# A change to a kernel

A Trainium2 kernel in raw Bass. Each change is traced through the code before it is run; then its result is given, and at the end why.

## The inputs

From the reference program:

~~~python
kernel_name = 'mk_xattn_seq_d2_seqx_r4_294ca2'
~~~

The reference program's inputs, by name, type and shape:

~~~text
x: float32 [16, 112, 320]
ctx_768: float32 [16, 375, 192]
L0_xattn_Wq: float32 [320, 320]
L0_xattn_Wk: float32 [192, 320]
L0_xattn_Wv: float32 [192, 320]
L0_xattn_Wq_ca: float32 [4, 320]
L0_xattn_Wk_ca: float32 [192, 320]
L0_xattn_Wv_ca: float32 [192, 320]
L0_xattn_Wout: float32 [320, 320]
L0_xattn_b_out: float32 [320]
L1_xattn_Wq: float32 [320, 320]
L1_xattn_Wk: float32 [192, 320]
L1_xattn_Wv: float32 [192, 320]
L1_xattn_Wo: float32 [320, 320]
L1_xattn_bo: float32 [320]
~~~

## The kernel

This version passes the check below. Parts that the changes do not touch are left out, as marked.

~~~python
from contextlib import ExitStack
import concourse.bass as bass
from concourse import mybir
F32 = mybir.dt.float32
F32R = mybir.dt.float32r
ALU = mybir.AluOpType
ACT = mybir.ActivationFunctionType
AX = mybir.AxisListType.X
B, SQ, HID = 16, 112, 320
SK, CAD, NTOK = 375, 192, 4
SKE = SK - NTOK
SKP = SK + 1
H0, D0 = 8, 40
H1, D1 = 20, 16
KC, NKC = 125, 3
P = 128
SCALE0 = float(D0) ** -0.5
SCALE1 = float(D1) ** -0.5
KV_COLS = 1344
W_K0, W_K1, W_V0, W_V1 = 0, 320, 704, 1024
C_KV = 0
C_WQ0 = 2 * KV_COLS
C_WQ1 = C_WQ0 + 3 * HID
C_WO1 = C_WQ1 + 3 * HID
C_WO0 = C_WO1 + 3 * HID
C_ALL = C_WO0 + 3 * HID
# ... lines 27 to 32 left out
MT_BUFS = 4
UNITS = [
    ([("V1_0", -1)], [("q1T_0", -1)], [("V1_1", -1)], [("W2", 1), ("PV2", 0)]),
    ([("q1T_1", -1), ("V1_2", -1)], [("q1T_2", -1)], [("q0", 1)], [("N1a", -2), ("K1_0", 0)]),
    ([("K1_1", 0)], [("S3", 0)], [("N1b", -2), ("S2_0", 1)], [("S2_1", 1)]),
    ([("K1_2", 0)], [("K0_0", 1)], [("hn1T", -2)], [("K0_1", 1)]),
    ([("K0_2", 1)], [("N0", 0), ("p3T", 0)], [("out1", -2)], [("q0T_0", 1)]),
    ([("hn0T", 0)], [("V0_0", 1), ("q0T_1", 1)], [("out0", 0)], [("T2_0", 1)]),
# ... lines 41 to 48 stand in the diff
            if 0 <= t + off < B and not (off == 1 and t < 0)]
ORDER = [(name, 0) for name in FIRST_UNITS] + [
    u for t in ITERATIONS for i in range(SLOTS) for phase in PHASES for u in units_of(t, i, phase)]
AT = {u: n for n, u in enumerate(ORDER)}
# ... lines 53 to 67 left out
def scored_at(t, i, before=0):
# ... lines 69 to 73 left out
def xattn_kernel(nc, xT, xpad, ctxT, caS, caT, w_all, w_ca, wqT, bd96, consts, bias, out):
    g_rows = nc.dram_tensor("g_rows", [B, 3, 32, HID], F32, kind="Internal").ap()
    with ExitStack() as ctx:
        def sb(name, shape, dt=F32):
            return ctx.enter_context(nc.sbuf_tensor(name, shape, dt))
        def sem(name):
            return ctx.enter_context(nc.semaphore(name))
        WH = sb("WH", [P, C_ALL], F32R)
        WL = sb("WL", [P, C_ALL], F32R)
        arena = sb("arena", [P, 4928])
        stage = sb("stage", [P, 4, NKC, SKP])
        PT = arena[:, 0:2688].rearrange("p (s k n) -> p s k n", s=2, k=NKC)
# ... lines 86 to 89 left out
        k0_stack = sb("k0_stack", [P, H0, SKP], F32R)
        k1_stack = [sb(f"k1_stack{i}", [P, H1 // 2, SKP], F32R) for i in range(2)]
        v0 = sb("v0", [P, NKC, H0 * 64])
        v1 = [sb(f"v1_{i}", [P, NKC, H1 * 32]) for i in range(2)]
        ctx_raw = sb("ctx_raw", [P, 2, SKP])
        ctx_hi = [sb(f"ctx_hi{i}", [P, 2, SKP], F32R) for i in range(2)]
        ctx_lo = [sb(f"ctx_lo{i}", [P, SKP], F32R) for i in range(2)]
        x_raw = sb("x_raw", [P, 3, SQ])
# ... lines 98 to 101 left out
        q1T = sb("q1T", [P, H1 // 2, 2, SQ], F32R)
        odd_rows = sb("odd_rows", [P, 1])
# ... lines 104 to 115 left out
        caT_sb = sb("caT_sb", [P, 2, B * NTOK])
        gst = sb("gst", [96, HID], F32R)
        ca_raw = sb("ca_raw", [96, SQ])
        ca_st = sb("ca_st", [96, SQ], F32R)
# ... lines 120 to 126 left out
        mask3 = cst[:, 136:160].rearrange("p (c h) -> p c h", c=3)
# ... lines 128 to 134 left out
        p3 = sb("p3", [SQ, H0, NTOK])
        p3w = sb("p3w", [SQ, 3, H0 * NTOK])
        p3T = sb("p3T", [96, SQ], F32R)
        negmax3 = sb("negmax3", [SQ, H0])
# ... lines 139 to 163 stand in the diff
        bankX = [ctx.enter_context(nc.psum_tensor(f"bankX{i}", [P, 512], F32)) for i in range(2)]
# ... lines 165 to 171 stand in the diff
        bias_loaded = sem("bias_loaded")
        const_loaded = sem("const_loaded")
        w_rounded = sem("w_rounded")
        w_split = sem("w_split")
        zeroed = sem("zeroed")
        q1T_zeroed = sem("q1T_zeroed")
        q1T_cleared = sem("q1T_cleared")
        q1T_rounded = sem("q1T_rounded")
        v_cleared = sem("v_cleared")
        token_done = sem("token_done")
        token_drained = sem("token_drained")
        gq_done = sem("gq_done")
        gq_drained = sem("gq_drained")
        g_done = sem("g_done")
        g_rounded = sem("g_rounded")
        g_split = sem("g_split")
        g_stored = sem("g_stored")
# ... lines 189 to 216 left out
        x_split = sem("x_split")
        ctx_split = sem("ctx_split")
# ... lines 219 to 227 left out
        p3_split = sem("p3_split")
        rec_done = sem("rec_done")
# ... lines 230 to 236 stand in the diff
            nch = 3 if r < 4 else 2
            moves = []
            for part, src in enumerate((k1_lo, k1_hi, k1_hi)):
                to = 64 * (r % 2) + D1 * part
                moves.append((k1_stack[b % 2][to:to + D1, r // 2:r // 2 + 4 * (nch - 1) + 1:4, :].bitcast(F32),
# ... lines 242 to 245 left out
        def _(sp):
# ... lines 247 to 250 left out
            def load_weights(i):
                sp.dma_start(raw_weights[i], weight_part(i, w_all)).then_inc(w_loaded[i], 16)
            def load_x(b):
                if b > 0:
                    sp.wait_ge(x_split, b)
                    sp.wait_ge(ca_split, b)
                    sp.wait_ge(unit_filled, filled("W2", b - 1))
                sp.dma_start(x_raw[:, :, :].rearrange("p c q -> p (c q)").unsqueeze(1), xT_cols[:, b:b + 1, :])\
                    .then_inc(x_loaded, 16)
                sp.dma_start(ca_raw[:, :].unsqueeze(1), caS_cols[:, b:b + 1, :]).then_inc(ca_loaded, 16)
            def load_ctx(b):
                if b > 0:
                    sp.wait_ge(ctx_split, b)
                sp.dma_start(ctx_raw[:, :, :].rearrange("p c n -> p (c n)").unsqueeze(1), ctx_cols[:, b:b + 1, :])\
                    .then_inc(ctx_loaded, 16)
            def load_xp(b):
                if b > 0:
                    sp.wait_ge(xb_ready, b)
                    sp.wait_ge(unit_filled, filled("PV2", b - 1))
# ... lines 270 to 276 stand in the diff
                for r in rs:
                    nch = 3 if r < 2 else 2
                    for part, src in enumerate((k0_lo, k0_hi, k0_hi)):
                        to = D0 * part
# ... lines 281 to 322 stand in the diff
                    load_x(t + 2)
                    load_ctx(t + 2)
# ... lines 325 to 330 left out
                if 0 <= t - 2:
                    sp.wait_ge(bank_drained[bank("out1", t - 2)], drained("out1", t - 2))
                    sp.dma_start(out[t - 2], x1b[t % 2][:, :]).then_inc(out_stored[t % 2], 16)
            for i in range(2):
                sp.wait_ge(out_stored[i], 16 * (B // 2))
        @block.gpsimd
        def _(pool):
            def rounded(hi, src):
                rows, cols = src.shape
                return nc.gpsimd.tensor_tensor(hi, src, one[0:rows, :].broadcast_to((rows, cols)), ALU.mult)
            def split_ca(b):
# ... lines 342 to 349 stand in the diff
                pool.wait_ge(x_loaded, 16 * (b + 1))
                pool.wait_ge(ca_split, b + 1)
# ... lines 352 to 383 stand in the diff
            def normalise2(b):
                pool.wait_ge(rsum2_done, b + 1)
                pool.wait_ge(w2_expanded if b == 0 else ctx_split, b + 1)
                nc.gpsimd.tensor_tensor(prob2[0:SQ], prob2[0:SQ],
                                        rsum2[:, :].unsqueeze(2).broadcast_to((SQ, H0, SQ)),
                                        ALU.mult).then_inc(prob2_ready, 1)
# ... lines 390 to 405 left out
            def stack_k1(b, rs):
                if b >= 2:
                    pool.wait_ge(st_done, NUMBER[1, b - 2, G1 - 1] + 1)
                pool.wait_ge(bank_drained[bank("K1_2", b)], drained("K1_2", b))
                for r in rs:
# ... lines 411 to 445 stand in the diff
                        nc.gpsimd.memset(v1[i][:, :, :].rearrange("p k (h d) -> p k h d", d=32)[:, :, :, D1:D1 + 1],
                                         1.0).then_inc(zeroed, 1)
# ... lines 448 to 459 left out
        def _(act):
            def round_weights(i):
                act.wait_ge(w_loaded[i], 16)
# ... lines 463 to 471 stand in the diff
                n = NUMBER[g]
                dst = PT[:, n % 2]
# ... lines 474 to 479 stand in the diff
                        .then_inc(exp_done, 1)
                else:
                    nc.scalar.activation(dst[0:KC], bankST[0:KC, :, 0:GROUP * SQ], ACT.Exp).then_inc(exp_done, 1)
            def place_m(g):
                layer, b, k = g
                n = NUMBER[g]
                src = mT[:, n % MT_BUFS, :].bitcast(F32)
                act.wait_ge(mT_copied, n + 1)
                if layer == 0:
                    act.dma_start(q0T[M_ROW0:M_ROW0 + 1, GROUP * k:GROUP * k + GROUP, :].bitcast(F32),
                                  src.unsqueeze(1)).then_inc(m0_placed, 16)
                else:
                    act.dma_start(q1T[M_ROW1:M_ROW1 + 1, 2 * k:2 * k + 2, :, :].bitcast(F32),
                                  src.unsqueeze(1)).then_inc(m1_placed, 16)
            def exps2(b, half):
                act.wait_ge(max2_done, 2 * b + half + 1)
                X = bankX[bank(f"S2_{half}", b)]
                for h in range(4 * half, 4 * half + 4):
                    last = nc.scalar.activation(prob2[0:SQ, h, :], X[0:SQ, (h % 4) * SQ:(h % 4 + 1) * SQ], ACT.Exp,
                                                bias=negmax2[:, h:h + 1], accum_out=sum2[:, h:h + 1])
                last.then_inc(bank_drained[bank(f"S2_{half}", b)], 1)
            def unit(name, b):
                X = bankX[bank(name, b)]
# ... lines 503 to 515 left out
                if kind == "K1":
# ... lines 517 to 519 left out
                    rows = P if i < 2 else 64
                    nc.scalar.activation(k1_hi[0:rows, i, :].bitcast(F32R), X[0:rows, 0:SKP], ACT.Copy)\
                        .then_inc(k1_rounded, 1)
                elif kind == "K0":
                    if i == 0 and b >= 1:
                        act.wait_ge(k0_stacked, 16 * DMAS_K0 * b)
                    rows = 120 if i < 2 else 80
                    nc.scalar.activation(k0_hi[0:rows, i, :].bitcast(F32R), X[0:rows, 0:SKP], ACT.Copy)\
# ... lines 528 to 534 stand in the diff
                                         X[0:KC, 0:HID].rearrange("p (h d) -> p h d", h=H0), ACT.Copy)\
                        .then_inc(free, 1)
                elif kind == "V1":
                    if i == 0 and b < 2:
                        act.wait_ge(zeroed, 6 + b)
# ... lines 540 to 544 left out
                elif kind == "q0":
                    if b == 0:
                        act.wait_ge(zeroed, 1)
                    dst = qn[:, 0:H0 * 120].rearrange("p (h a d) -> p h a d", h=H0, a=3)[:, :, 0:3:2, :]
                    src = X[0:SQ, 0:HID].rearrange("p (h d) -> p h d", h=H0).unsqueeze(2)
                    nc.scalar.activation(dst, src.broadcast_to((SQ, H0, 2, D0)), ACT.Copy, scale=SCALE0)\
                        .then_inc(q0_rounded, 1)
                elif kind == "q1":
                    dst = qn[:, :].rearrange("p (h a d) -> p h a d", h=H1, a=4)[:, :, 0:3:2, :]
                    src = X[0:SQ, 0:HID].rearrange("p (h d) -> p h d", h=H1).unsqueeze(2)
                    nc.scalar.activation(dst, src.broadcast_to((SQ, H1, 2, D1)), ACT.Copy, scale=SCALE1)\
                        .then_inc(q1_rounded, 1)
                elif kind == "q0T":
                    if b >= 1:
                        act.wait_ge(st_done, NUMBER[0, b - 1, i] + 1)
                    nc.scalar.activation(q0T[0:M_ROW0, 4 * i:4 * i + 4, :].rearrange("p h q -> p (h q)"),
                                         X[0:M_ROW0, 0:4 * SQ], ACT.Copy).then_inc(free, 1)
                elif kind == "q1T":
                    g = 4 if i < 2 else 2
                    if b == 0:
                        act.wait_ge(q1T_cleared, 1)
# ... lines 566 to 570 left out
                elif kind == "W2":
                    if b >= 1:
                        act.wait_ge(w2_expanded, b)
                    nc.scalar.activation(w2s[:, :], X[0:96, 0:SQ], ACT.Copy, scale=SCALE0).then_inc(w2_rounded, 1)
                elif kind == "T2":
                    nc.scalar.activation(prob2T[0:SQ, 4 * i:4 * i + 4, :].rearrange("p h q -> p (h q)"),
                                         X[0:SQ, 0:4 * SQ], ACT.Copy).then_inc(free, 1)
# ... lines 578 to 584 left out
                elif kind == "p3T":
                    nc.scalar.activation(p3T[:, :], X[0:96, 0:SQ], ACT.Copy).then_inc(free, 1)
            def round_p3(b):
                act.wait_ge(p3_ready, b + 1)
# ... lines 589 to 613 stand in the diff
                    for u in units_of(t, i, 0):
                        unit(*u)
# ... lines 616 to 623 left out
                    for phase in (2, 3):
                        for u in units_of(t, i, phase):
                            unit(*u)
# ... lines 627 to 653 stand in the diff
                nc.vector.tensor_scalar(gq[:, m, :].rearrange("p (b h k) -> p h b k", b=B, h=H0),
                                        gq_banks[m].rearrange("p (h b k) -> p h b k", h=H0, b=B), SCALE0, None,
# ... lines 656 to 664 stand in the diff
                                                      op1=ALU.subtract)
            def maximum(g, pair):
                layer, b, k = g
                n = NUMBER[g]
                keys = SKE if layer == 0 else SK
# ... lines 670 to 676 left out
            def copy_o(g):
# ... lines 678 to 680 left out
                if layer == 0:
                    dst, src = o0T[:, 2 * k:2 * k + 2, :].rearrange("p c q -> p (c q)"), bankO[:, 0:2 * SQ]
                else:
                    at = (2 + n % 2) * SQ
                    dst, src = o1T[:, k, :], bankO[:, at:at + SQ]
                nc.vector.tensor_copy(dst, src).then_inc(o_copied, 1)
            def normalised(name, b, dst, X, heads, width, d, rec, ready):
                dve.wait_ge(unit_filled, filled(name, b))
                src = X[0:SQ, 0:heads * width].rearrange("p (h w) -> p h w", h=heads)
                nc.vector.reciprocal(rec.unsqueeze(2), src[:, :, d:d + 1]).then_inc(rec_done, 1)
# ... lines 691 to 694 left out
            def unit(name, b):
                X = bankX[bank(name, b)]
# ... lines 697 to 699 left out
                if kind == "K1":
                    dve.wait_ge(k1_rounded, 3 * b + i + 1)
                    rows = P if i < 2 else 64
                    nc.vector.tensor_tensor(k1_lo[0:rows, i, :].bitcast(F32R), X[0:rows, 0:SKP],
                                            k1_hi[0:rows, i, :], ALU.subtract).then_inc(free, 1)
# ... lines 705 to 754 left out
                elif kind in ("hn0T", "hn1T", "x1T"):
# ... lines 756 to 759 left out
                    nc.vector.tensor_tensor(act_hi[64:128, 2, :], X[0:64, 2 * SQ:3 * SQ],
                                            act_hi[0:64, 2, :].bitcast(F32), ALU.subtract).then_inc(free, 1)
# ... lines 762 to 766 left out
            def reciprocal2(b):
                dve.wait_ge(bank_drained[bank("S2_0", b)], drained("S2_0", b))
                dve.wait_ge(bank_drained[bank("S2_1", b)], drained("S2_1", b))
                nc.vector.reciprocal(rsum2[:, :], sum2[:, :]).then_inc(rsum2_done, 1)
            def normalise3(b):
# ... lines 772 to 776 left out
                nc.vector.tensor_tensor(p3[:, :, :], p3[:, :, :],
                                        rsum3[:, :].unsqueeze(2).broadcast_to((SQ, H0, NTOK)), ALU.mult)\
                    .then_inc(p3_ready, 1)
            def split_p3(b):
                dve.wait_ge(p3_rounded, b + 1)
# ... lines 782 to 804 stand in the diff
                    if g:
                        maximum(g, 0)
                    for u in units_of(t, i, 0):
                        unit(*u)
# ... lines 809 to 827 left out
        def _(pe):
            pe.wait_ge(const_loaded, 16)
            def token_products():
                pe.wait_ge(w_ca_loaded, 32)
                for n in range(2):
                    for c in range(3):
                        m = P if c < 2 else 64
                        for a in range(2):
                            k = P if a == 0 else 64
                            last = nc.tensor.matmul(bankST[0:m, n, c * 64:c * 64 + 64],
                                                    wca[0:k, a, n * HID + c * P:n * HID + c * P + m],
                                                    caT_sb[0:k, a, :], start=(a == 0), stop=(a == 1))
                    last.then_inc(token_done, 1)
            spans = [(0, 0, 4, True, False), (1, 3, 4, False, True), (1, 4, 7, True, False), (2, 6, 7, False, True),
                     (2, 7, 8, True, True)]
            def query_keys(m):
                if m == 0:
                    pe.wait_ge(w_qT_loaded, 16)
                    pe.wait_ge(token_drained, 1)
# ... lines 847 to 853 stand in the diff
                if m == 0:
                    pe.wait_ge(w_loaded[4], 16)
# ... lines 856 to 865 stand in the diff
                    last = nc.tensor.matmul(dst, lhs, rhs, start=(n == 0), stop=(n == len(passes) - 1))
                return last
            def unit(name, b):
                X = bankX[bank(name, b)]
# ... lines 870 to 873 left out
                if kind in ("K0", "K1"):
                    hi, lo = ctx_hi[b % 2], ctx_lo[b % 2]
# ... lines 876 to 884 stand in the diff
                        (WH[:, a], hi[:, 0, :]), (WH[:, a], lo[:, :]), (WL[:, a], hi[:, 0, :]),
                        (WH[:, c], hi[:, 1, :]), (WL[:, c], hi[:, 1, :])])
                elif kind in ("V0", "V1"):
                    hi, lo = ctx_hi[b % 2], ctx_lo[b % 2]
                    at = W_V0 if kind == "V0" else W_V1
# ... lines 890 to 896 stand in the diff
                elif kind in ("q0", "q1", "out0", "out1"):
# ... lines 898 to 916 stand in the diff
                        hi, lo, w = act_hi, act_lo, C_WO1
                    w0, w1, w2 = (slice(w + HID * c, w + HID * c + HID) for c in range(3))
# ... lines 919 to 924 left out
                    last = in_parts(X[0:SQ, 0:HID], passes)
                elif kind == "q0T":
                    if i == 0:
                        pe.wait_ge(bank_drained[bank("q0", b)], drained("q0", b))
                    for h in range(4):
                        c = 120 * (4 * i + h)
                        last = nc.tensor.transpose(X[0:120, h * SQ:h * SQ + SQ],
                                                   qn[:, c:c + 120].bitcast(F32), ident[0:SQ, 0:SQ])
                elif kind == "q1T":
                    if i == 0:
                        pe.wait_ge(bank_drained[bank("q1", b)], drained("q1", b))
                    for g in range(4 if i < 2 else 2):
                        c = 128 * (4 * i + g)
                        last = nc.tensor.transpose(X[:, g * SQ:g * SQ + SQ],
                                                   qn[:, c:c + 128].bitcast(F32), ident[0:SQ, 0:SQ])
                elif kind in ("hn0T", "hn1T", "x1T"):
                    src, of = {"hn0T": (hn0, "N0"), "hn1T": (hn1, "N1b"), "x1T": (x1, "out0")}[kind]
# ... lines 942 to 1030 left out
            def shifted_scores(g):
# ... lines 1032 to 1053 left out
                last.then_inc(st_done, 1)
            def attend(g, transposed):
# ... lines 1056 to 1064 left out
                src = PT[:, n % 2]
# ... lines 1066 to 1069 left out
                for c, j in at_once:
                    h = GROUP * k + j
                    if layer == 0:
                        keys = KC if c < 2 else KC - NTOK
                        dst = bankO[64 * (j % 2):64 * (j % 2) + 64, (j // 2) * SQ:(j // 2 + 1) * SQ]
                        v = v0[0:keys, c, 64 * h:64 * h + 64]
                    else:
                        keys = KC
                        at = (2 + n % 2) * SQ
                        dst = bankO[32 * j:32 * j + 32, at:at + SQ]
                        v = v1[b % 2][0:keys, c, 32 * h:32 * h + 32]
# ... lines 1081 to 1099 stand in the diff
                    g, before, late = scored_at(t, i), scored_at(t, i, 1), scored_at(t, i, LAG)
                    if g:
                        scores(g, 0)
                    for u in units_of(t, i, 0):
                        unit(*u)
# ... lines 1105 to 1140 left out
    caT = np.zeros((128, 2, B * NTOK), f)
# ... lines 1142 to 1145 left out
        for at, m in ((W_K0, L0_xattn_Wk), (W_K1, L1_xattn_Wk), (W_V0, L0_xattn_Wv), (W_V1, L1_xattn_Wv)):
# ... lines 1147 to 1153 left out
    w_ca = np.zeros((128, 2, 2 * HID), f)
# ... lines 1155 to 1157 left out
    wqT = np.zeros((384, H0, 64), f)
    wqT[0:HID, :, 0:D0] = np.asarray(L0_xattn_Wq).T.reshape(HID, H0, D0)
    wqT = np.ascontiguousarray(wqT.reshape(3, 128, H0 * 64).transpose(1, 0, 2))
# ... lines 1161 to 1183 left out
~~~

## The check

Each version is built for the chip and then run in the instruction-level simulator with its race detector on. The run must end, and the outputs must be finite and agree with the reference within bounds. A version can fail by a data race, a semaphore race, a deadlock, NaN or inf, wrong values, a read of memory that it has not written, or a refusal by the build. The simulator fills memory that was never written with NaN and refuses most reads of bytes that still belong to an earlier tile.

## Change 1, to the kernel above

~~~diff
--- before.py
+++ after.py
@@ -41,8 +41,8 @@
     ([("x1T", 0)], [("V0_1", 1), ("T2_1", 1)], [("q1", 0)], [("V0_2", 1)]),
 ]
 PHASES = range(4)
-FIRST_UNITS = ["W2", "q0", "K0_0", "K0_1", "K0_2", "S2_0", "S2_1", "q0T_0", "q0T_1", "T2_0", "T2_1",
-               "V0_0", "V0_1", "V0_2"]
+FIRST_UNITS = ["K0_0", "K0_1", "K0_2", "W2", "q0", "S2_0", "S2_1", "q0T_0", "q0T_1", "V0_0", "V0_1", "V0_2", "T2_0",
+               "T2_1"]
 ITERATIONS = range(0, B + 2)
 def units_of(t, i, phase):
     return [(name, t + off) for name, off in UNITS[i][phase]
@@ -139,25 +139,30 @@
         sum3 = sb("sum3", [SQ, H0])
         rsum3 = sb("rsum3", [SQ, H0])
         wca = gq[:, 0:3, :].rearrange("p m n -> p (m n)")[:, 0:1280].rearrange("p (a n) -> p a n", a=2)
-        wqT_sb = arena[:, 0:1536].rearrange("p (c n) -> p c n", c=3)
+        wqT_sb = v0[:, :, :]
         stage_flat = stage[:, :, :, :].rearrange("p a c n -> p (a c n)")
-        k2bd = v1[0][:, :, 0:512]
-        v2bd = v0[:, :, :]
-        g_hi, g_lo = (v1[i][:, 0:2, :].rearrange("p k n -> p (k n)").rearrange("p (m n) -> p m n", m=4)
-                      for i in range(2))
+        v1_flat = [v1[i][:, :, :].rearrange("p k n -> p (k n)") for i in range(2)]
+        first_head, last_head = (0, 3, 6), (4, 7, 8)
+        k2bd, v2bd = (v1_flat[i][:, 0:768].rearrange("p (c h n) -> p c h n", c=3, h=4) for i in range(2))
+        g_hi, g_lo = (k1_stack[0][:, :, :].rearrange("p h n -> p (h n)")[:, 4 * HID * i:4 * HID * i + 4 * HID]
+                      .rearrange("p (m n) -> p m n", m=4) for i in range(2))
         def weight_part(i, whole):
             if i in (1, 3):
                 kv = whole[:, C_KV:C_WQ0].rearrange("p (c n) -> p c n", c=2)
                 return kv[:, :, W_K0:W_K0 + HID] if i == 1 else kv[:, :, W_K1:KV_COLS]
-            return whole[:, {0: slice(C_WQ0, C_WQ1), 2: slice(C_WQ1, C_WO0), 4: slice(C_WO0, C_ALL)}[i]].unsqueeze(1)
+            at = {0: C_WQ0, 2: C_WQ1, 4: C_WO0, 5: C_WO1}[i]
+            return whole[:, at:at + 3 * HID].unsqueeze(1)
         raw_weights = [
             arena[:, 0:3 * HID].unsqueeze(1),
             arena[:, 3 * HID:5 * HID].rearrange("p (c n) -> p c n", c=2),
-            v1[1][:, :, :].rearrange("p k n -> p (k n)").unsqueeze(1),
+            arena[:, 5 * HID:8 * HID].unsqueeze(1),
             stage_flat[:, 0:2 * (KV_COLS - W_K1)].rearrange("p (c n) -> p c n", c=2),
-            arena[:, 5 * HID:8 * HID].unsqueeze(1),
+            v1_flat[0][:, 768:768 + 3 * HID].unsqueeze(1),
+            v1_flat[1][:, 768:768 + 3 * HID].unsqueeze(1),
         ]
-        wo0_raw = arena[:, 5 * HID:8 * HID].rearrange("p (c n) -> p c n", c=3)
+        split_order = [1, 0, 3, 4, 2, 5]
+        parts_split = {i: n + 1 for n, i in enumerate(split_order)}
+        wo0_raw = v1_flat[0][:, 768:768 + 3 * HID].rearrange("p (c n) -> p c n", c=3)
         bankS = ctx.enter_context(nc.psum_tensor("bankS", [P, 2, 512], F32))
         bankST = ctx.enter_context(nc.psum_tensor("bankST", [P, NKC, 512], F32))
         bankO = ctx.enter_context(nc.psum_tensor("bankO", [P, 512], F32))
@@ -165,7 +170,7 @@
         bank_mT = bankO[0:GROUP, 0:SQ]
         gq_banks = [bankST[:, 2, :], bankO[:, :], bankS[:, 0, :], bankS[:, 1, :]]
         g_banks = [bankST[:, 0, :], bankST[:, 1, :], bankST[:, 2, :], bankO[:, :]]
-        w_loaded = [sem(f"w_loaded{i}") for i in range(5)]
+        w_loaded = [sem(f"w_loaded{i}") for i in range(6)]
         w_ca_loaded = sem("w_ca_loaded")
         w_qT_loaded = sem("w_qT_loaded")
         bd_loaded = sem("bd_loaded")
@@ -230,7 +235,9 @@
         hn0_ready = sem("hn0_ready")
         hn1_ready = sem("hn1_ready")
         out_stored = [sem(f"out_stored{i}") for i in range(2)]
-        pool_chain = sem("pool_chain")
+        ca_rounded = sem("ca_rounded")
+        x_chain = sem("x_chain")
+        ctx_chain = sem("ctx_chain")
         splits = {u: n for n, u in enumerate(u for u in ORDER if u[0] in ("hn0T", "x1T", "hn1T"))}
         recips = {u: n for n, u in enumerate(u for u in ORDER if u[0] in ("N0", "N1a", "N1b"))}
         def k1_moves(b, r):
@@ -270,7 +277,7 @@
                 sp.dma_start(xp[:, :].unsqueeze(1), xp_cols[:, b:b + 1, :]).then_inc(xp_loaded, 16)
             def stack_k0(b, rs):
                 if b == 0:
-                    sp.wait_ge(zeroed, 4)
+                    sp.wait_ge(zeroed, 2)
                 else:
                     sp.wait_ge(st_done, NUMBER[0, b - 1, 1] + 1)
                 sp.wait_ge(bank_drained[bank("K0_2", b)], drained("K0_2", b))
@@ -281,42 +288,45 @@
                         sp.dma_start(k0_stack[to:to + D0, r:r + 3 * (nch - 1) + 1:3, :].bitcast(F32),
                                      src[D0 * r:D0 * r + D0, 0:nch, :]).then_inc(k0_stacked, 16)
             def stack_k1(b, rs):
-                if b == 0:
-                    sp.wait_ge(zeroed, 4)
-                elif b >= 2:
+                if b < 2:
+                    sp.wait_ge(zeroed, 5)
+                else:
                     sp.wait_ge(st_done, NUMBER[1, b - 2, G1 - 1] + 1)
                 sp.wait_ge(bank_drained[bank("K1_2", b)], drained("K1_2", b))
                 for r in rs:
                     for dst, src in k1_moves(b, r):
                         sp.dma_start(dst, src).then_inc(k1_stacked[b % 2], 16)
             sp.dma_start(cst[:, :], consts).then_inc(const_loaded, 16)
+            sp.dma_start(caT_sb[:, :, :], caT).then_inc(w_ca_loaded, 16)
+            sp.dma_start(wca, w_ca).then_inc(w_ca_loaded, 16)
+            load_weights(1)
+            load_ctx(0)
+            sp.dma_start(wqT_sb, wqT).then_inc(w_qT_loaded, 16)
             sp.dma_start(bd[:, :, :], bd96).then_inc(bd_loaded, 16)
             load_x(0)
             load_weights(0)
-            load_ctx(0)
-            load_weights(1)
-            sp.dma_start(caT_sb[:, :, :], caT).then_inc(w_ca_loaded, 16)
-            sp.dma_start(wca, w_ca).then_inc(w_ca_loaded, 16)
-            load_xp(0)
             load_weights(4)
             load_weights(3)
-            sp.wait_ge(w_split, 2)
-            sp.dma_start(wqT_sb, wqT).then_inc(w_qT_loaded, 16)
+            load_xp(0)
             load_weights(2)
+            load_weights(5)
             sp.dma_start(bias_sb[:, :, :], bias).then_inc(bias_loaded, 16)
             load_ctx(1)
             load_x(1)
             stack_k0(0, range(3))
             for m in range(4):
                 sp.wait_ge(g_split, m + 1)
-                for part, src in enumerate((g_lo, g_hi, g_hi)):
-                    sp.dma_start(g_rows[4 * m:4 * m + 4, part], src[:, m, :]).then_inc(g_stored, 16)
+                for j in range(2):
+                    rows = slice(4 * (2 * m + j), 4 * (2 * m + j) + 4)
+                    for part, src in enumerate((g_lo, g_hi, g_hi)):
+                        sp.dma_start(g_rows[:, part, rows, :],
+                                     src[64 * j:64 * j + 64, m, :].bitcast(F32)).then_inc(g_stored, 16)
             for t in ITERATIONS:
                 if t < B:
                     if t > 0:
                         sp.wait_ge(unit_filled, filled("out0", t - 1))
                     else:
-                        sp.wait_ge(g_stored, 16 * 12)
+                        sp.wait_ge(g_stored, 16 * 24)
                     sp.dma_start(gst[:, :].bitcast(F32), g_rows[t].rearrange("a r n -> (a r) n"))\
                         .then_inc(g_loaded, 16)
                 if t + 2 < B:
@@ -342,8 +352,10 @@
                 pool.wait_ge(ca_loaded, 16 * (b + 1))
                 if b > 0:
                     pool.wait_ge(unit_filled, filled("S2_1", b - 1))
-                rounded(ca_st[:, :], ca_raw[:, :]).then_inc(pool_chain, 1)
-                pool.wait_ge(pool_chain, 5 * b + 1)
+                else:
+                    pool.wait_ge(ctx_split, 1)
+                rounded(ca_st[:, :], ca_raw[:, :]).then_inc(ca_rounded, 1)
+                pool.wait_ge(ca_rounded, b + 1)
                 nc.gpsimd.tensor_tensor(ca_st[32:64, :], ca_raw[32:64, :], ca_st[32:64, :].bitcast(F32),
                                         ALU.subtract).then_inc(ca_split, 1)
             def split_x(b):
@@ -352,32 +364,32 @@
                 if b > 0:
                     pool.wait_ge(unit_filled, filled("q0", b - 1))
                 rounded(x_hi[:, :, :].rearrange("p c q -> p (c q)"),
-                        x_raw[:, :, :].rearrange("p c q -> p (c q)")).then_inc(pool_chain, 1)
-                pool.wait_ge(pool_chain, 5 * b + 2)
+                        x_raw[:, :, :].rearrange("p c q -> p (c q)")).then_inc(x_chain, 1)
+                pool.wait_ge(x_chain, 2 * b + 1)
                 nc.gpsimd.tensor_tensor(x_lo[:, :, :], x_raw[:, 0:2, :], x_hi[:, 0:2, :].bitcast(F32),
-                                        ALU.subtract).then_inc(pool_chain, 1)
-                pool.wait_ge(pool_chain, 5 * b + 3)
+                                        ALU.subtract).then_inc(x_chain, 1)
+                pool.wait_ge(x_chain, 2 * b + 2)
                 nc.gpsimd.tensor_tensor(x_hi[64:128, 2, :], x_raw[64:128, 2, :],
                                         x_hi[64:128, 2, :].bitcast(F32), ALU.subtract).then_inc(x_split, 1)
             def split_ctx(b):
                 pool.wait_ge(ctx_loaded, 16 * (b + 1))
-                pool.wait_ge(x_split, b + 1)
                 if b > 0:
+                    pool.wait_ge(x_split, b + 1)
                     pool.wait_ge(w2_expanded, b + 1)
                 if b >= 2:
                     pool.wait_ge(unit_filled, filled("V1_2", b - 2))
                 hi, lo = ctx_hi[b % 2], ctx_lo[b % 2]
                 rounded(hi[:, :, :].rearrange("p c n -> p (c n)"),
-                        ctx_raw[:, :, :].rearrange("p c n -> p (c n)")).then_inc(pool_chain, 1)
-                pool.wait_ge(pool_chain, 5 * b + 4)
+                        ctx_raw[:, :, :].rearrange("p c n -> p (c n)")).then_inc(ctx_chain, 1)
+                pool.wait_ge(ctx_chain, 2 * b + 1)
                 nc.gpsimd.tensor_tensor(lo[:, :], ctx_raw[:, 0, :], hi[:, 0, :].bitcast(F32),
-                                        ALU.subtract).then_inc(pool_chain, 1)
-                pool.wait_ge(pool_chain, 5 * b + 5)
+                                        ALU.subtract).then_inc(ctx_chain, 1)
+                pool.wait_ge(ctx_chain, 2 * b + 2)
                 nc.gpsimd.tensor_tensor(hi[64:128, 1, :], ctx_raw[64:128, 1, :],
                                         hi[64:128, 1, :].bitcast(F32), ALU.subtract).then_inc(ctx_split, 1)
             def expand_w2(b):
                 pool.wait_ge(bank_drained[bank("W2", b)], drained("W2", b))
-                pool.wait_ge(ctx_split if b == 0 else x_split, b + 1)
+                pool.wait_ge(x_split, b + 1)
                 nc.gpsimd.tensor_tensor(
                     w2bd[:, :, :], w2s[:, :].bitcast(F32).unsqueeze(1).broadcast_to((96, H0, SQ)),
                     mask96.unsqueeze(2).broadcast_to((96, H0, SQ)), ALU.mult).then_inc(w2_expanded, 1)
@@ -411,35 +423,36 @@
                     for dst, src in k1_moves(b, r):
                         pool.dma_start(dst, src).then_inc(k1_stacked_pool[b % 2], 16)
             nc.gpsimd.memset(qn[:, :].bitcast(F32), 0.0).then_inc(zeroed, 1)
+            nc.gpsimd.memset(k0_stack[:, :, :].bitcast(F32), 1.0).then_inc(zeroed, 1)
+            nc.gpsimd.memset(odd_rows[:, :], 1.0).then_inc(q1T_zeroed, 1)
+            pool.wait_ge(q1T_zeroed, 1)
+            nc.gpsimd.memset(odd_rows[0:64, :], 0.0).then_inc(q1T_zeroed, 1)
             pool.wait_ge(const_loaded, 16)
+            split_ctx(0)
             split_ca(0)
             split_x(0)
-            split_ctx(0)
             expand_w2(0)
-            for tile in (k0_stack, *k1_stack):
-                nc.gpsimd.memset(tile[:, :, :].bitcast(F32), 1.0).then_inc(zeroed, 1)
             normalise2(0)
+            pool.wait_ge(gq_done, 4)
+            nc.gpsimd.memset(v0[:, :, :], 0.0).then_inc(v_cleared, 1)
+            pool.wait_ge(v_cleared, 1)
+            nc.gpsimd.memset(v0[:, :, :].rearrange("p k (h d) -> p k h d", d=64)[:, :, :, D0:D0 + 1], 1.0)\
+                .then_inc(zeroed, 1)
+            nc.gpsimd.memset(q1T[:, :, :, :].bitcast(F32), 0.0).then_inc(q1T_cleared, 1)
             add_bias0(0)
             split_ca(1)
             split_x(1)
             pool.wait_ge(x_split, 2)
-            nc.gpsimd.memset(odd_rows[:, :], 1.0).then_inc(q1T_zeroed, 1)
-            pool.wait_ge(q1T_zeroed, 1)
-            nc.gpsimd.memset(odd_rows[0:64, :], 0.0).then_inc(q1T_zeroed, 1)
-            pool.wait_ge(q1T_zeroed, 2)
-            nc.gpsimd.memset(q1T[:, :, :, :].bitcast(F32), 0.0).then_inc(q1T_cleared, 1)
-            pool.wait_ge(g_done, 4)
-            nc.gpsimd.memset(v0[:, :, :], 0.0).then_inc(v_cleared, 1)
-            pool.wait_ge(v_cleared, 1)
-            nc.gpsimd.memset(v0[:, :, :].rearrange("p k (h d) -> p k h d", d=64)[:, :, :, D0:D0 + 1], 1.0)\
-                .then_inc(zeroed, 1)
             for t in ITERATIONS:
                 if t + 1 < B:
                     expand_w2(t + 1)
                     split_ctx(t + 1)
                 if t == 0:
-                    pool.wait_ge(g_stored, 16 * 12)
                     pool.wait_ge(ctx_split, 2)
+                    nc.gpsimd.memset(k1_stack[1][:, :, :].bitcast(F32), 1.0).then_inc(zeroed, 1)
+                    pool.wait_ge(w_split, 6)
+                    pool.wait_ge(g_stored, 16 * 24)
+                    nc.gpsimd.memset(k1_stack[0][:, :, :].bitcast(F32), 1.0).then_inc(zeroed, 1)
                     for i in range(2):
                         nc.gpsimd.memset(v1[i][:, :, :], 0.0).then_inc(v_cleared, 1)
                         pool.wait_ge(v_cleared, 2 + i)
@@ -463,9 +476,7 @@
                 nc.scalar.activation(weight_part(i, WH), raw_weights[i], ACT.Copy).then_inc(w_rounded, 1)
             def round_g(m):
                 act.wait_ge(g_done, m + 1)
-                if m == 0:
-                    act.wait_ge(gq_done, 4)
-                nc.scalar.activation(g_hi[:, m, :].bitcast(F32R), g_banks[m][:, 0:HID], ACT.Copy)\
+                nc.scalar.activation(g_hi[:, m, :], g_banks[m][:, 0:HID], ACT.Copy)\
                     .then_inc(g_rounded, 1)
             def exps(g):
                 layer, b, k = g
@@ -474,6 +485,8 @@
                 act.wait_ge(st_done, n + 1)
                 if n >= 2:
                     act.wait_ge(pv_done, n - 1)
+                else:
+                    act.wait_ge(w_split, 6)
                 if layer == 0:
                     nc.scalar.activation(dst[0:KC, 0:2, :], bankST[0:KC, 0:2, 0:GROUP * SQ], ACT.Exp)
                     nc.scalar.activation(dst[0:KC - NTOK, 2, :], bankST[0:KC - NTOK, 2, 0:GROUP * SQ], ACT.Exp)\
@@ -528,7 +541,7 @@
                         .then_inc(k0_rounded, 1)
                 elif kind == "V0":
                     if i == 0 and b == 0:
-                        act.wait_ge(zeroed, 5)
+                        act.wait_ge(zeroed, 3)
                     elif i == 0:
                         act.wait_ge(pv_done, NUMBER[0, b - 1, 1] + 1)
                     nc.scalar.activation(v0[0:KC, i, :].rearrange("p (h d) -> p h d", h=H0)[:, :, 0:D0],
@@ -589,25 +602,26 @@
                 src = p3[:, :, :].rearrange("p h n -> p (h n)").unsqueeze(1)
                 nc.scalar.activation(p3w[:, 0:3:2, :].bitcast(F32R), src.broadcast_to((SQ, 2, H0 * NTOK)), ACT.Copy)\
                     .then_inc(p3_rounded, 1)
+            round_weights(1)
             round_weights(0)
-            unit("W2", 0)
-            round_weights(1)
-            unit("q0", 0)
             for i in range(3):
                 unit(f"K0_{i}", 0)
-            exps2(0, 0)
-            exps2(0, 1)
+            unit("W2", 0)
+            unit("q0", 0)
+            unit("S2_0", 0)
+            unit("S2_1", 0)
+            round_weights(3)
             unit("q0T_0", 0)
             unit("q0T_1", 0)
-            round_weights(2)
-            unit("T2_0", 0)
-            unit("T2_1", 0)
-            round_weights(3)
-            round_weights(4)
             for m in range(4):
                 round_g(m)
             for i in range(3):
                 unit(f"V0_{i}", 0)
+            round_weights(4)
+            unit("T2_0", 0)
+            unit("T2_1", 0)
+            round_weights(2)
+            round_weights(5)
             for t in ITERATIONS:
                 for i in range(SLOTS):
                     late, before = scored_at(t, i, LAG), scored_at(t, i, 1)
@@ -627,27 +641,20 @@
         @block.vector
         def _(dve):
             def split_weights(i):
-                dve.wait_ge(w_rounded, {0: 1, 1: 2, 2: 3, 3: 4, 4: 5}[i])
+                dve.wait_ge(w_rounded, parts_split[i])
                 nc.vector.tensor_tensor(weight_part(i, WL), raw_weights[i], weight_part(i, WH).bitcast(F32),
                                         ALU.subtract).then_inc(w_split, 1)
-            def drain_token_products():
-                for n, dst in enumerate((k2bd, v2bd)):
+            def drain_token_products(n):
+                for dst in (k2bd, v2bd)[n:n + 1]:
                     dve.wait_ge(token_done, n + 1)
                     for c in range(3):
                         rows = P if c < 2 else 64
                         src = bankST[0:rows, n, c * 64:c * 64 + 64]
-                        mask = mask3[0:rows, c, :]
-                        if n == 0:
-                            last = nc.vector.tensor_tensor(
-                                dst[0:rows, c].rearrange("p (h n) -> p h n", h=H0),
-                                src.unsqueeze(1).broadcast_to((rows, H0, B * NTOK)),
-                                mask.unsqueeze(2).broadcast_to((rows, H0, B * NTOK)), ALU.mult)
-                        else:
-                            last = nc.vector.tensor_tensor(
-                                dst[0:rows, c].rearrange("p (b h n) -> p b h n", b=B, h=H0),
-                                src.rearrange("p (b n) -> p b n", b=B).unsqueeze(2)
-                                .broadcast_to((rows, B, H0, NTOK)),
-                                mask.unsqueeze(1).unsqueeze(3).broadcast_to((rows, B, H0, NTOK)), ALU.mult)
+                        heads = slice(first_head[c], last_head[c])
+                        nh = last_head[c] - first_head[c]
+                        last = nc.vector.tensor_tensor(
+                            dst[0:rows, c, 0:nh, :], src.unsqueeze(1).broadcast_to((rows, nh, B * NTOK)),
+                            mask3[0:rows, c, heads].unsqueeze(2).broadcast_to((rows, nh, B * NTOK)), ALU.mult)
                     last.then_inc(token_drained, 1)
             def drain_query_keys(m):
                 dve.wait_ge(gq_done, m + 1)
@@ -656,9 +663,7 @@
                                         ALU.mult).then_inc(gq_drained, 1)
             def split_g(m):
                 dve.wait_ge(g_rounded, m + 1)
-                if m == 0:
-                    dve.wait_ge(w_split, 5)
-                nc.vector.tensor_tensor(g_lo[:, m, :].bitcast(F32R), g_banks[m][:, 0:HID], g_hi[:, m, :],
+                nc.vector.tensor_tensor(g_lo[:, m, :], g_banks[m][:, 0:HID], g_hi[:, m, :],
                                         ALU.subtract).then_inc(g_split, 1)
             def scaled_lo(dst, src, scale, hi):
                 return nc.vector.scalar_tensor_tensor(out=dst, in0=src, scalar=scale, in1=hi, op0=ALU.mult,
@@ -782,23 +787,25 @@
                 nc.vector.tensor_tensor(p3w[:, 1, :].bitcast(F32R), p3[:, :, :].rearrange("p h n -> p (h n)"),
                                         p3w[:, 0, :], ALU.subtract).then_inc(p3_split, 1)
             dve.wait_ge(const_loaded, 16)
-            split_weights(0)
-            unit("W2", 0)
+            drain_token_products(0)
             split_weights(1)
-            unit("q0", 0)
+            drain_token_products(1)
             for i in range(3):
                 unit(f"K0_{i}", 0)
+            unit("W2", 0)
+            split_weights(0)
+            for m in range(4):
+                drain_query_keys(m)
+            unit("q0", 0)
             unit("S2_0", 0)
             unit("S2_1", 0)
-            drain_token_products()
+            split_weights(3)
             reciprocal2(0)
             for m in range(4):
-                drain_query_keys(m)
+                split_g(m)
+            split_weights(4)
             split_weights(2)
-            split_weights(3)
-            split_weights(4)
-            for m in range(4):
-                split_g(m)
+            split_weights(5)
             for t in ITERATIONS:
                 for i in range(SLOTS):
                     g, before, late = scored_at(t, i), scored_at(t, i, 1), scored_at(t, i, LAG)
@@ -847,7 +854,8 @@
                 for c, h0, h1, start, stop in spans:
                     k = P if c < 2 else 64
                     cols = slice(h0 * B * NTOK, h1 * B * NTOK)
-                    last = nc.tensor.matmul(gq_banks[m][:, cols], wqT_sb[0:k, c, m * P:m * P + P], k2bd[0:k, c, cols],
+                    keys = k2bd[0:k, c, h0 - first_head[c]:h1 - first_head[c], :].rearrange("p h n -> p (h n)")
+                    last = nc.tensor.matmul(gq_banks[m][:, cols], wqT_sb[0:k, c, m * P:m * P + P], keys,
                                             start=start, stop=stop)
                 last.then_inc(gq_done, 1)
             def out_values(m):
@@ -856,10 +864,14 @@
                     pe.wait_ge(token_drained, 2)
                 if m >= 2:
                     pe.wait_ge(gq_drained, m - 1)
-                for c in range(3):
-                    k = P if c < 2 else 64
-                    last = nc.tensor.matmul(g_banks[m][:, 0:HID], v2bd[0:k, c, m * P:m * P + P], wo0_raw[0:k, c, :],
-                                            start=(c == 0), stop=(c == 2))
+                pieces = [[c for c in range(3) if first_head[c] <= h < last_head[c]] for h in (2 * m, 2 * m + 1)]
+                for n in range(max(len(cs) for cs in pieces)):
+                    for j, cs in enumerate(pieces):
+                        if n < len(cs):
+                            k, h = P if cs[n] < 2 else 64, 2 * m + j - first_head[cs[n]]
+                            last = nc.tensor.matmul(g_banks[m][64 * j:64 * j + 64, 0:HID],
+                                                    v2bd[0:k, cs[n], h, :], wo0_raw[0:k, cs[n], :],
+                                                    start=(n == 0), stop=(n == len(cs) - 1))
                 last.then_inc(g_done, 1)
             def in_parts(dst, passes):
                 for n, (lhs, rhs) in enumerate(passes):
@@ -876,9 +888,9 @@
                     if kind == "K0" and i == 0:
                         pe.wait_ge(ctx_split, b + 1)
                         if b == 0:
-                            pe.wait_ge(w_split, 2)
+                            pe.wait_ge(w_split, parts_split[1])
                     if kind == "K1" and i == 0 and b == 0:
-                        pe.wait_ge(w_split, 4)
+                        pe.wait_ge(w_split, parts_split[3])
                     at, m = (W_K1 + P * i, P) if kind == "K1" else (W_K0 + 120 * i, 120 if i < 2 else 80)
                     a, c = slice(at, at + m), slice(KV_COLS + at, KV_COLS + at + m)
                     last = in_parts(X[0:m, 0:SKP], [
@@ -890,7 +902,7 @@
                     a, c = slice(at, at + HID), slice(KV_COLS + at, KV_COLS + at + HID)
                     k = slice(KC * i, KC * i + KC)
                     if kind == "V0" and b == 0 and i == 0:
-                        pe.wait_ge(w_split, 4)
+                        pe.wait_ge(w_split, parts_split[3])
                     last = in_parts(X[0:KC, 0:HID], [
                         (hi[:, 0, k], WH[:, a]), (lo[:, k], WH[:, a]), (hi[:, 0, k], WL[:, a]),
                         (hi[:, 1, k], WH[:, c]), (hi[:, 1, k], WL[:, c])])
@@ -898,19 +910,19 @@
                     if kind == "q0":
                         pe.wait_ge(x_split, b + 1)
                         if b == 0:
-                            pe.wait_ge(w_split, 1)
+                            pe.wait_ge(w_split, parts_split[0])
                         hi, lo, w = x_hi, x_lo, C_WQ0
                     elif kind == "q1":
                         pe.wait_ge(bank_drained[bank("x1T", b)], drained("x1T", b))
                         if b == 0:
-                            pe.wait_ge(w_split, 3)
+                            pe.wait_ge(w_split, parts_split[2])
                         hi, lo, w = act_hi, act_lo, C_WQ1
                     elif kind == "out0":
                         pe.wait_ge(bank_drained[bank("hn0T", b)], drained("hn0T", b))
                         pe.wait_ge(bank_drained[bank("p3T", b)], drained("p3T", b))
                         pe.wait_ge(g_loaded, 16 * (b + 1))
                         if b == 0:
-                            pe.wait_ge(w_split, 5)
+                            pe.wait_ge(w_split, parts_split[4])
                         hi, lo, w = act_hi, act_lo, C_WO0
                     else:
                         pe.wait_ge(bank_drained[bank("hn1T", b)], drained("hn1T", b))
@@ -1081,19 +1093,24 @@
                     last = nc.tensor.matmul(dst, v, src[0:keys, c, SQ * j:SQ * j + SQ], start=(c == 0),
                                             stop=(c == NKC - 1))
                 last.then_inc(pv_done, 1)
-            for name in FIRST_UNITS[:7]:
-                unit(name, 0)
             token_products()
+            query_keys(0)
+            for i in range(3):
+                unit(f"K0_{i}", 0)
+            unit("W2", 0)
+            for m in range(1, 4):
+                query_keys(m)
+            unit("q0", 0)
+            unit("S2_0", 0)
+            unit("S2_1", 0)
+            for m in range(4):
+                out_values(m)
             unit("q0T_0", 0)
             unit("q0T_1", 0)
-            for m in range(4):
-                query_keys(m)
+            for i in range(3):
+                unit(f"V0_{i}", 0)
             unit("T2_0", 0)
             unit("T2_1", 0)
-            for m in range(4):
-                out_values(m)
-            for i in range(3):
-                unit(f"V0_{i}", 0)
             attended = transposed = 0
             for t in ITERATIONS:
                 for i in range(SLOTS):
~~~

### Trace

1. Hunks in order.
- FIRST_UNITS: order of the 14 prologue units on bankX.
- Buffers: `wqT_sb` to v0; `k2bd`, `v2bd` to v1[0]/v1[1] columns 0:768; `g_hi`, `g_lo` to k1_stack[0]; raw weights become six parts; `split_order`, `parts_split` are new.
- Semaphores: `pool_chain` becomes `ca_rounded`, `x_chain`, `ctx_chain`; `w_loaded` has 6.
- SP: load order, `zeroed` thresholds, 24 g stores.
- Pool: split order, memset order, waits.
- ACT: `round_g`, `exps`, V0 wait, prologue order, `unit("S2_0", 0)` for `exps2`.
- DVE: compact token drains, prologue order, `split_g`.
- PE: compact keys, per-head `out_values`, `parts_split` waits, prologue order.

2. Unit order. PE issues K0_0..2, W2, q0, S2_0, S2_1, q0T_0, q0T_1, V0_0..2, T2_0, T2_1, exactly FIRST_UNITS. ACT runs the same sequence; DVE runs its subset K0, W2, q0, S2 in that sequence. The AT numbering therefore agrees with the fills.

3. Extents. v0 is 3×512 = 1536 columns, equal to wqT. v1 is 3×640 = 1920; tokens use 0:768 = 3·4·64, and raw parts 4 and 5 use 768:1728. Arena parts occupy 0:960, 960:1600, 1600:2560. k1_stack[0] has 10·376 = 3760 columns; g_hi takes 0:1280 and g_lo 1280:2560. Nothing overlaps within these sums.

4. Weight numbering. `split_order = [1, 0, 3, 4, 2, 5]` gives {1:1, 0:2, 3:3, 4:4, 2:5, 5:6}. ACT rounds 1, 0, 3, 4, 2, 5 and DVE splits 1, 0, 3, 4, 2, 5. Part 2 now covers only WQ1, so is WO1 present for out1? Part 5 starts at C_WO1. `out1` shows no count for it, but the first `exps` waits `w_split, 6`, and out1(0) lies behind attention produced from those exponentials. Ordered.

5. Compact keys. With D0 = 40, rows 0..127 touch heads 0-3, rows 128..255 heads 3-6, rows 256..319 heads 6-7. That equals first_head (0,3,6), last_head (4,7,8). The spans read local heads c0 0:4, c1 0:1 and 1:4, c2 0:1 and 1:2. Chunk 2 has nh = 2, so the unwritten local heads 2-3 are never read, and k = 64 there avoids unwritten rows 64-127. Column order stays (h, token).

6. `out_values`. Head pieces: 0:[0], 1:[0], 2:[0], 3:[0,1], 4:[1], 5:[1], 6:[1,2], 7:[2]. For m=1, n=0 issues j=0 (start, stop) and j=1 (start); n=1 issues j=1 chunk 1 (stop). For m=3, j=0 opens with chunk 1, j=1 does chunk 2, then j=0 adds chunk 2. Could j=1's start clear j=0's bits in the same bank? The Trainium skill's PSUM page says the zero region is the bank times the quadrants written. Outputs 0:64 and 64:128 are different quadrants, so the open sum survives. Each operand starts at SBUF row 0, so these are not row tiles with differing starts.

7. Layout of g. Partition 64j + 4b + n holds head 2m+j, batch b, token n. The store targets `g_rows[:, part, rows, :]` with rows 4(2m+j)..+4: 16×4×320 against 64×320, in the same element order. Row = 4h+n, the order that the old (b h n) block gave. Stores: 4·2·3 = 24, and both waits ask 16·24 = 384. Source dim 0 alone carries partitions.

8. PSUM reuse. Tokens use bankST 0 and 1; query keys use bankST 2, bankO, bankS 0, bankS 1. `out_values(0)` overwrites bankST 0 after `token_drained, 2`; m=2 takes bankST 2 after gq_drained 1; m=3 takes bankO after 2. Could the first scores meet undrained bankS? V0_0 on PE waits `w_split` 3, and DVE's split 3 follows all four `drain_query_keys`. The g banks are left by `split_g`, which precedes DVE's first `maximum`, on which the shifted scores depend. No collision appears.

9. v0 lifetime. Pool waits `gq_done, 4` before clearing it, so every wqT read has ended. ACT V0_0 waits `zeroed, 3`. Pool increments: qn 1, k0_stack 2, v0 ones 3, k1_stack[1] 4, k1_stack[0] 5, v1[0] 6, v1[1] 7. SP waits 2 for k0 and 5 for k1; V1 waits 6+b. Every threshold names the right memset.

10. v1 and k1_stack[0] lifetime. Pool waits `w_split, 6` (parts 4, 5 read by ACT and DVE) and `g_stored` 384. The latter follows g_split, g_rounded, g_done, hence PE's reads of v2bd and wo0_raw. k2bd's reads ended at gq_done 4. `round_g` loses its gq_done wait, but g_hi no longer covers k2bd. `split_g` loses its w_split wait; g_lo no longer covers raw weights.

11. PT. Raw parts 0-2 sit under PT slots. `exps` with n < 2 waits `w_split, 6`, closing that overlap; later slots are behind pv_done.

12. Pool chains. For b, x_chain rises by 2 with waits 2b+1, 2b+2; ctx_chain likewise; ca_rounded by 1. The old count was five per batch (ca 1, x 2, ctx 2), so all five moved. `split_ca(0)` waits ctx_split 1, issued just before. `expand_w2(0)` waits x_split 1. The removed `q1T_zeroed, 2` guarded odd_rows: q1T_cleared now fires after a later Pool memset, and each core runs its share in order, so completion of the later covers the earlier.

13. Deadlock walk. DVE's token drain 0 needs only w_ca. PE query_keys(0) needs token_drained 1. K0 needs ctx_split 1 and w_split 1; neither waits on x any more. W2 uses x_loaded and bd_loaded. DVE split 0 follows K0 and W2 and needs ACT's second rounding, already issued. PE q0 then has w_split 2. S2 needs Pool's expand after W2 drains. ACT round 3 follows S2; DVE split 3, reciprocal2, Pool normalise2, v0 memset, then ACT V0. PE out_values needs w_loaded 4 and early gq drains, so q0T, which ACT takes before round_g, does arrive. Apart from a free bank, T2 needs normalise2 only. No cycle.

14. `unit("S2_0", 0)` on ACT: its branch is in left-out lines. The loops pass every unit name through `unit`, including S2_0 and S2_1, which supports but does not print the branch.

15. `split_g` gives in1 as `g_hi[:, m, :]`, now F32R without a bitcast, and writes F32R. Other subtractions bitcast that operand. The Trainium skill treats an F32R DMA source as float32 and states no ban on such a Vector input; the value is already rounded. One PSUM input only, both 4-byte types. This is a small build risk, not a finding.

16. Weighing: no certain fault. The riskiest new access is the g split in k1_stack[0], later cleared to 1.0; `pool.wait_ge(g_stored, 16 * 24)` closes it. Residual doubt lies in the unseen S2 branch and the F32R operand. The forecast is a pass.

Verdict before the run: it passes the check (chance of passing: 84 in 100).

### Result

The version passed the check. It also gave the right result on a Trainium2 chip.

## Why change 1 passed

A near version failed with a data race:

~~~text
RaceCondition: Single-core race (core 0)
WRITE(stage) without proper synchronization with prior op WRITE(stage) that updates w_loaded4 to 16, but this WRITE only waited on w_loaded4 >= 0. Both are SDMA packets (numbered per (queue, engine) ring, over the whole run, in the order their producers registered them): prior is packets on HWDGE queue of SP (qSPDynamicHW) engines 0,1,2,3,4,5,6,7,8,9,10,11,12,13,14,15 (#10 on engine 0); current is packets on HWDGE queue of SP (qSPDynamicHW) engines 0,1,2,3,4,5,6,7,8,9,10,11,12,13,14,15 (#11 on engine 0): same ring (engine 0), but no packet from #10 up to (not including) #11 carries DMB or WB,  [cut]
[cut]
~~~

From that version to this one (the hunks that bear on the fault; 9 others are left out):

~~~diff
--- before.py
+++ after.py
@@ -142,6 +142,7 @@
         wqT_sb = v0[:, :, :]
         stage_flat = stage[:, :, :, :].rearrange("p a c n -> p (a c n)")
-        k2bd = v1[0][:, :, 0:512]
-        v2bd = v1[1][:, :, 0:512]
+        v1_flat = [v1[i][:, :, :].rearrange("p k n -> p (k n)") for i in range(2)]
+        first_head, last_head = (0, 3, 6), (4, 7, 8)
+        k2bd, v2bd = (v1_flat[i][:, 0:768].rearrange("p (c h n) -> p c h n", c=3, h=4) for i in range(2))
         g_hi, g_lo = (k1_stack[0][:, :, :].rearrange("p h n -> p (h n)")[:, 4 * HID * i:4 * HID * i + 4 * HID]
                       .rearrange("p (m n) -> p m n", m=4) for i in range(2))
@@ -150,15 +151,17 @@
                 kv = whole[:, C_KV:C_WQ0].rearrange("p (c n) -> p c n", c=2)
                 return kv[:, :, W_K0:W_K0 + HID] if i == 1 else kv[:, :, W_K1:KV_COLS]
-            return whole[:, {0: slice(C_WQ0, C_WQ1), 2: slice(C_WQ1, C_WO0), 4: slice(C_WO0, C_ALL)}[i]].unsqueeze(1)
+            at = {0: C_WQ0, 2: C_WQ1, 4: C_WO0, 5: C_WO1}[i]
+            return whole[:, at:at + 3 * HID].unsqueeze(1)
         raw_weights = [
             arena[:, 0:3 * HID].unsqueeze(1),
             arena[:, 3 * HID:5 * HID].rearrange("p (c n) -> p c n", c=2),
-            arena[:, 0:6 * HID].unsqueeze(1),
+            arena[:, 5 * HID:8 * HID].unsqueeze(1),
             stage_flat[:, 0:2 * (KV_COLS - W_K1)].rearrange("p (c n) -> p c n", c=2),
-            stage_flat[:, 4 * HID:7 * HID].unsqueeze(1),
+            v1_flat[0][:, 768:768 + 3 * HID].unsqueeze(1),
+            v1_flat[1][:, 768:768 + 3 * HID].unsqueeze(1),
         ]
-        split_order = [1, 0, 3, 4, 2]
+        split_order = [1, 0, 3, 4, 2, 5]
         parts_split = {i: n + 1 for n, i in enumerate(split_order)}
-        wo0_raw = stage_flat[:, 4 * HID:7 * HID].rearrange("p (c n) -> p c n", c=3)
+        wo0_raw = v1_flat[0][:, 768:768 + 3 * HID].rearrange("p (c n) -> p c n", c=3)
         bankS = ctx.enter_context(nc.psum_tensor("bankS", [P, 2, 512], F32))
         bankST = ctx.enter_context(nc.psum_tensor("bankST", [P, NKC, 512], F32))
~~~

The easiest place to break was the staging of raw weights, because `load_weights(4)` and `load_weights(3)` are issued back to back on SP with no wait between them.

In the near version, part 3 was `stage_flat[:, 0:2 * (KV_COLS - W_K1)]`, columns 0:2048, and part 4 was `stage_flat[:, 4 * HID:7 * HID]`, columns 1280:2240. Columns 1280:2048 were written by both. The message names the earlier write to `stage` by its semaphore, `w_loaded4`; the later write is likely the load of part 3.

The rule comes from the message, and the Trainium skill's DMA page agrees: sharing a queue does not order two DMAs' writes.

Here `v1_flat[0][:, 768:768 + 3 * HID].unsqueeze(1)` moves part 4 to columns 768:1728 of `v1[0]`. This needs the compact `k2bd` in `0:768`, since the near version's `v1[0][:, :, 0:512]` spread over flat columns 0:512, 640:1152 and 1280:1792. `pool.wait_ge(w_split, 6)` and `pool.wait_ge(g_stored, 16 * 24)` hold the later clearing of `v1` until these temporary readers are done.

The trace in hindsight. The forecast was right. Steps 3 and 10 decided it: disjoint columns for tokens and raw parts, then waits before reuse. Step 3 did not place part 3, which alone occupies `stage` columns 0:2048 among the raw parts.

Step 13 is false in "token drain 0 needs only w_ca": DVE first runs `dve.wait_ge(const_loaded, 16)`, and PE waits on it too. The walk still has no cycle, since that load is SP's first. Step 15 is too wide in "Other subtractions bitcast that operand": the K1 branch passes `k1_hi[0:rows, i, :]` and `split_p3` passes `p3w[:, 0, :]` with no bitcast at that operand.

Step 8's link from `maximum` to the shifted scores, step 13's "T2 needs normalise2 only", step 14, and the path to out1 in step 4 rested on left-out lines. The result settles the doubts about the S2 branch and the F32R operand: the build took both and the values were right.

To carry over. When load buffers are moved into borrowed memory, compute each one's column range and check it against every other load in flight; two DMAs on one queue with overlapping destinations need a completion wait between them or disjoint ranges.
